# Whole-tower kernel in raw Bass: patch embedding, causal attention and a gated FFN as a software-pipelined five-engine schedule with hand-placed semaphores

A Trainium2 kernel in raw Bass, reviewed for correctness before it was run.

## The reference

~~~python
import numpy as np
import jax
import jax.numpy as jnp
def _softmax(x, axis=-1):
    return jax.nn.softmax(x, axis=axis)
def _gelu(x):
    return jax.nn.gelu(x, approximate=True)
def _silu(x):
    return jax.nn.silu(x)
def _sigmoid(x):
    return jax.nn.sigmoid(x)
def _layernorm(x, axis=-1, eps=1e-05):
    m = jnp.mean(x, axis=axis, keepdims=True)
    v = jnp.var(x, axis=axis, keepdims=True)
    return (x - m) / jnp.sqrt(v + eps)
def _scatter_add(tgt, idx, src, axis=0):
    return tgt.at[idx].add(src)
def _segment_sum(src, seg, n):
    return jax.ops.segment_sum(src, seg, n)
kernel_name = 'mk_vit_tower_d1_tok_img1024_r4_75a554'
def setup_inputs(seed: int=0):
    np.random.seed(seed)
    _w = jnp.asarray
    def _rec_inputs():
        import jax
        import jax.numpy as jnp
        _rk = jax.random.key(seed)
        x = -0.00016672 + 0.999947 * jax.random.normal(jax.random.fold_in(_rk, 1), (64, 3, 224, 224), jnp.float32)
        return x
    x = _rec_inputs()
    def _L0_tok_setup():
        import jax, jax.numpy as jnp
        import numpy as np
        P = 16
        DIM = 256
        CH = 3
        H = W_IMG = 96
        BATCH = 64
        PATCH_DIM = CH * P * P
        def positional_embedding(dim):
            d = dim // 2
            w = jnp.power(10000.0 * jnp.ones(d, dtype=jnp.float32), 2.0 * jnp.arange(d, dtype=jnp.float32) / d)
            sin = jnp.sin(w)
            cos = jnp.cos(w)
            return jnp.stack([sin, cos], axis=1).reshape(-1)
        key = jax.random.key(seed)
        k1, k2, k3 = jax.random.split(key, 3)
        x = jax.random.normal(k1, (BATCH, CH, H, W_IMG), dtype=jnp.float32)
        W = jax.random.normal(k2, (DIM, PATCH_DIM), dtype=jnp.float32) * (1.0 / np.sqrt(PATCH_DIM))
        b = jax.random.normal(k3, (DIM,), dtype=jnp.float32) * 0.02
        return {'x': x, 'W': W, 'b': b}
    _L0_tok_all = _L0_tok_setup()
    _L0_tok_in = {k: v for k, v in _L0_tok_all.items() if k in ('W', 'b')}
    del _L0_tok_all
    def _L0_attn_setup():
        import jax, jax.numpy as jnp
        import numpy as np
        D_MODEL = 256
        SCALE = float(np.sqrt(D_MODEL))
        key = jax.random.key(seed)
        k1, k2, k3 = jax.random.split(key, 3)
        input_data = jax.random.normal(k1, (4, 512, D_MODEL), dtype=jnp.float32)
        qk = jax.random.normal(k2, (D_MODEL, D_MODEL), dtype=jnp.float32) / SCALE
        ov = jax.random.normal(k3, (D_MODEL, D_MODEL), dtype=jnp.float32) / SCALE
        return {'input_data': input_data, 'qk': qk, 'ov': ov}
    _L0_attn_all = _L0_attn_setup()
    _L0_attn_in = {k: v for k, v in _L0_attn_all.items() if k in ('qk', 'ov')}
    del _L0_attn_all
    def _L0_ffn_setup():
        import jax, jax.numpy as jnp
        import numpy as np
        DIM = 256
        def _reference_tuple_inner(x, W_r, W_k, W_v, mu_r, mu_k):
            B, T, C = x.shape
            x_prev = jnp.concatenate([jnp.zeros((B, 1, C), x.dtype), x[:, :-1, :]], axis=1)
            xr = mu_r * x + (1.0 - mu_r) * x_prev
            xk = mu_k * x + (1.0 - mu_k) * x_prev
            r = jax.nn.sigmoid(jnp.einsum('btc,dc->btd', xr, W_r))
            k = jnp.einsum('btc,dc->btd', xk, W_k)
            k_act = jnp.square(jax.nn.relu(k))
            out = r * jnp.einsum('btc,dc->btd', k_act, W_v)
            new_state = x[:, -1, :]
            return (out, new_state)
        key = jax.random.key(seed)
        ks = jax.random.split(key, 6)
        B, T, C = (8, 512, DIM)
        x = jax.random.normal(ks[0], (B, T, C), dtype=jnp.float32)
        s = 1.0 / np.sqrt(C)
        W_r = jax.random.uniform(ks[1], (C, C), jnp.float32, -s, s)
        W_k = jax.random.uniform(ks[2], (C, C), jnp.float32, -s, s)
        W_v = jax.random.uniform(ks[3], (C, C), jnp.float32, -s, s)
        mu_r = jax.random.uniform(ks[4], (C,), jnp.float32)
        mu_k = jax.random.uniform(ks[5], (C,), jnp.float32)
        return {'x': x, 'W_r': W_r, 'W_k': W_k, 'W_v': W_v, 'mu_r': mu_r, 'mu_k': mu_k}
    _L0_ffn_all = _L0_ffn_setup()
    _L0_ffn_in = {k: v for k, v in _L0_ffn_all.items() if k in ('W_r', 'W_k', 'W_v', 'mu_r', 'mu_k')}
    del _L0_ffn_all
    return {'x': x, 'L0_tok_W': _L0_tok_in['W'], 'L0_tok_b': _L0_tok_in['b'], 'L0_attn_qk': _L0_attn_in['qk'], 'L0_attn_ov': _L0_attn_in['ov'], 'L0_ffn_W_r': _L0_ffn_in['W_r'], 'L0_ffn_W_k': _L0_ffn_in['W_k'], 'L0_ffn_W_v': _L0_ffn_in['W_v'], 'L0_ffn_mu_r': _L0_ffn_in['mu_r'], 'L0_ffn_mu_k': _L0_ffn_in['mu_k']}
def reference(x, L0_tok_W, L0_tok_b, L0_attn_qk, L0_attn_ov, L0_ffn_W_r, L0_ffn_W_k, L0_ffn_W_v, L0_ffn_mu_r, L0_ffn_mu_k):
    import jax
    import jax.numpy as jnp
    def _L0_tok_ref(x, W, b):
        import jax, jax.numpy as jnp
        import numpy as np
        P = 16
        DIM = 256
        CH = 3
        H = W_IMG = 96
        BATCH = 64
        PATCH_DIM = CH * P * P
        def positional_embedding(dim):
            d = dim // 2
            w = jnp.power(10000.0 * jnp.ones(d, dtype=jnp.float32), 2.0 * jnp.arange(d, dtype=jnp.float32) / d)
            sin = jnp.sin(w)
            cos = jnp.cos(w)
            return jnp.stack([sin, cos], axis=1).reshape(-1)
        n, c, h_full, w_full = x.shape
        h, w = (h_full // P, w_full // P)
        patches = x.reshape(n, c, h, P, w, P)
        patches = patches.transpose(0, 2, 4, 3, 5, 1)
        patches = patches.reshape(n, h * w, P * P * c)
        y = jnp.einsum('npd,ed->npe', patches, W) + b
        pos = positional_embedding(DIM)
        return y + pos
    def _L0_attn_ref(input_data, qk, ov):
        import jax, jax.numpy as jnp
        import numpy as np
        D_MODEL = 256
        SCALE = float(np.sqrt(D_MODEL))
        S = input_data.shape[1]
        scores = jnp.einsum('bsd,de,bte->bst', input_data, qk, input_data) / SCALE
        causal = jnp.tril(jnp.ones((S, S), dtype=bool))
        scores = jnp.where(causal, scores, -jnp.inf)
        attn = jax.nn.softmax(scores, axis=-1)
        return jnp.einsum('bst,btd,de->bse', attn, input_data, ov)
    def _L0_ffn_ref(x, W_r, W_k, W_v, mu_r, mu_k):
        import jax, jax.numpy as jnp
        import numpy as np
        DIM = 256
        def _reference_tuple_inner(x, W_r, W_k, W_v, mu_r, mu_k):
            B, T, C = x.shape
            x_prev = jnp.concatenate([jnp.zeros((B, 1, C), x.dtype), x[:, :-1, :]], axis=1)
            xr = mu_r * x + (1.0 - mu_r) * x_prev
            xk = mu_k * x + (1.0 - mu_k) * x_prev
            r = jax.nn.sigmoid(jnp.einsum('btc,dc->btd', xr, W_r))
            k = jnp.einsum('btc,dc->btd', xk, W_k)
            k_act = jnp.square(jax.nn.relu(k))
            out = r * jnp.einsum('btc,dc->btd', k_act, W_v)
            new_state = x[:, -1, :]
            return (out, new_state)
        return _reference_tuple_inner(x, W_r, W_k, W_v, mu_r, mu_k)[0]
    h = _L0_tok_ref(x, L0_tok_W, L0_tok_b)
    h = h + _L0_attn_ref(_layernorm(h, axis=-1), L0_attn_qk, L0_attn_ov)
    h = h + _L0_ffn_ref(_layernorm(h, axis=-1), L0_ffn_W_r, L0_ffn_W_k, L0_ffn_W_v, L0_ffn_mu_r, L0_ffn_mu_k)
    return h
_drawn_inputs = setup_inputs
def setup_inputs(seed=0):
    import zlib
    import numpy as np
    out = dict(_drawn_inputs(seed))
    spreads = {}
    factors = {'L0_tok_b': 2.85, 'L0_ffn_W_r': 2.709, 'L0_ffn_mu_r': 8.0}
    for name, (base, spread) in spreads.items():
        noise = np.random.default_rng([zlib.crc32(name.encode()), seed]).standard_normal(out[name].shape)
        drawn = base * np.exp(spread * noise) if base else spread * noise
        out[name] = jnp.asarray(drawn.astype(out[name].dtype))
    for name, factor in factors.items():
        out[name] = (out[name] * factor).astype(out[name].dtype)
    return out
~~~

## The kernel

A first version; none has passed the check yet.

The kernel computes the whole tower block (16×16 patch embedding with position, layernorm plus causal attention, layernorm plus token-shift gated FFN) for 64 images, two images per step. Each step overlaps attention for step s, the FFN front for s-1, the FFN back for s-2, the store for s-3 and the embedding of the unit four steps ahead. The four PSUM tensors give each stream its own pair of banks. Most matmuls split their operands into float32r high and low parts and run three passes to keep near-fp32 accuracy. Semaphores only count up, and a rolled loop of eight steps computes its wait values from the loop variable.

~~~python
from contextlib import ExitStack
import concourse.bass as bass
from concourse import mybir
import numpy as np
F32 = mybir.dt.float32
F32R = mybir.dt.float32r
ALU = mybir.AluOpType
ACT = mybir.ActivationFunctionType
AX = mybir.AxisListType
N, CH, IMG, PS, D = 64, 3, 224, 16, 256
G = IMG // PS
T = G * G
TT = T // 2
PAIR = 2 * T
DC = D // 128
GI = 8
GP = GI * G
GROUPS = N // GI
STEPS = N // 2
SPG = GI // 2
HALF = IMG // 2
UNITS = [(0, 0, 4), (0, 4, 3), (1, 7, 4), (1, 11, 3)]
PC = CH * PS * PS // 128
SCALE = 1.0 / 16.0
EPS = 1e-5
MASKED = -(2.0 ** 126)
LOADS = GI * CH
UNROLL = 2 * SPG
class At:
    def __init__(self, off, base=None):
        self.off, self.base = off, base
    def __add__(self, k):
        return At(self.off + k, self.base)
    def times(self, k, c=0):
        return k * self.off + c if self.base is None else self.base * k + (k * self.off + c)
def reach(eng, sem, value):
    if not isinstance(value, int) or value > 0:
        eng.wait_ge(sem, value)
def block_kernel(nc, x, W, b, qk, ov, Wr, Wk, Wv, mu_r, mu_k, pos, out):
    with ExitStack() as ctx:
        def sb(name, shape, dt=F32):
            return ctx.enter_context(nc.sbuf_tensor(name, shape, dt))
        def ps(name):
            return ctx.enter_context(nc.psum_tensor(name, [128, 2, 512], F32))
        def sem(name):
            return ctx.enter_context(nc.semaphore(name))
        ident = sb("ident", [128, 128])
        mask_f = sb("mask_f", [TT, TT])
        ident_r = sb("ident_r", [TT, TT], F32R)
        mask_r = sb("mask_r", [TT, TT], F32R)
        minus_half = sb("minus_half", [TT, 4])
        bias = sb("bias", [128, DC])
        pos_s = sb("pos_s", [128, DC])
        mur = sb("mur", [128, DC])
        muk = sb("muk", [128, DC])
        WpH, WpL = sb("WpH", [128, PC, D], F32R), sb("WpL", [128, PC, D], F32R)
        qkH, qkL = sb("qkH", [128, DC, D], F32R), sb("qkL", [128, DC, D], F32R)
        ovH, ovL = sb("ovH", [128, DC, D], F32R), sb("ovL", [128, DC, D], F32R)
        WrH, WrL = sb("WrH", [128, DC, D], F32R), sb("WrL", [128, DC, D], F32R)
        WkH, WkL = sb("WkH", [128, DC, D], F32R), sb("WkL", [128, DC, D], F32R)
        WvH, WvL = sb("WvH", [128, DC, D], F32R), sb("WvL", [128, DC, D], F32R)
        pix = sb("pix", [GP, CH * PS, HALF])
        cut = sb("cut", [GP, G // 2, CH * PS * PS])
        patH, patL = sb("patH", [128, PC, 4 * GP], F32R), sb("patL", [128, PC, 4 * GP], F32R)
        hT = [sb(f"hT{g}", [128, DC, GI * T]) for g in range(2)]
        xn = sb("xn", [TT, 4, D])
        xnTH, xnTL = sb("xnTH", [128, DC, PAIR], F32R), sb("xnTL", [128, DC, PAIR], F32R)
        qAH, qAL = sb("qAH", [128, DC, PAIR], F32R), sb("qAL", [128, DC, PAIR], F32R)
        P = sb("P", [TT, 2, 3 * TT])
        PT = sb("PT", [TT, 2, 3 * TT])
        h2T = [sb(f"h2T{k}", [128, DC, PAIR]) for k in range(2)]
        xn2 = sb("xn2", [TT, 4, D])
        x2T = sb("x2T", [128, DC, 2, T + 1])
        dif = sb("dif", [128, DC, PAIR])
        xr, xk = sb("xr", [128, DC, PAIR]), sb("xk", [128, DC, PAIR])
        xrH, xrL = sb("xrH", [128, DC, PAIR], F32R), sb("xrL", [128, DC, PAIR], F32R)
        xkH, xkL = sb("xkH", [128, DC, PAIR], F32R), sb("xkL", [128, DC, PAIR], F32R)
        gate = sb("gate", [128, DC, PAIR])
        kk = sb("kk", [128, DC, PAIR])
        kkH, kkL = sb("kkH", [128, DC, PAIR], F32R), sb("kkL", [128, DC, PAIR], F32R)
        res = [sb(f"res{k}", [TT, 4, D]) for k in range(2)]
        stat = {v: sb(f"stat{v}", [TT, 4, 6]) for v in "XY"}
        mean_gap = {v: sb(f"mean_gap{v}", [TT, 4]) for v in "XY"}
        neg_mean2 = {v: sb(f"neg_mean2{v}", [TT, 4]) for v in "XY"}
        m2_eps = {v: sb(f"m2_eps{v}", [TT, 4]) for v in "XY"}
        var_eps = {v: sb(f"var_eps{v}", [TT, 4]) for v in "XY"}
        neg_mean = {v: sb(f"neg_mean{v}", [TT, 4]) for v in "XY"}
        rstd = {v: sb(f"rstd{v}", [TT, 4]) for v in "XY"}
        shift = {v: sb(f"shift{v}", [TT, 4]) for v in "XY"}
        neg_max = sb("neg_max", [TT, 2, 2])
        exp_bias = sb("exp_bias", [TT, 2, 2])
        row_sum = sb("row_sum", [TT, 2, 2])
        row_inv = sb("row_inv", [TT, 2, 2])
        psX, psY, psT, psZ = ps("psX"), ps("psY"), ps("psT"), ps("psZ")
        raw_p = [h2T[m].rearrange("p c t -> p (c t)")[:, 0:CH * PS * PS] for m in range(2)]
        raw_r, raw_k, raw_v, raw_qk, raw_ov = (
            t.rearrange("p c t -> p (c t)")[:, 0:DC * D].rearrange("p (c e) -> p c e", c=DC)
            for t in (xr, xk, gate, dif, kk))
        s_wp = sem("wp_loaded")
        s_w = sem("weights_loaded")
        s_const = sem("pool_constants")
        s_z0 = sem("memsets")
        s_zero = sem("x2T_zeroed")
        s_var0 = sem("bias_summed")
        s_wt = sem("weights_transposed")
        s_wh = sem("weights_high")
        s_wl = sem("weights_low")
        s_pix = [sem(f"pix_loaded{h}") for h in range(2)]
        s_cut = sem("unit_cut")
        s_zt, s_zh, s_zl = sem("z_transposed"), sem("z_high"), sem("z_low")
        s_zp, s_ze = sem("z_product"), sem("z_tokens")
        s_x1, s_x2, s_x3, s_x4, s_x5, s_x6, s_x7 = (sem(f"x{k}_pe") for k in range(1, 8))
        s_bn = {v: sem(f"bn{v}") for v in "XY"}
        s_ag = {v: sem(f"variance_parts{v}") for v in "XY"}
        s_var = {v: sem(f"var{v}") for v in "XY"}
        s_rstd = {v: sem(f"rstd_done{v}") for v in "XY"}
        s_shift = {v: sem(f"shift_done{v}") for v in "XY"}
        s_norm = {v: sem(f"normed{v}") for v in "XY"}
        s_x2h, s_x2l = sem("xnT_high"), sem("xnT_low")
        s_x3h, s_x3l = sem("q_high"), sem("q_low")
        s_max, s_ebias, s_exp, s_inv, s_prob = (
            sem("neg_max_done"), sem("exp_bias_done"), sem("exp_done"), sem("inverse_done"), sem("probs"))
        s_pt = sem("probsT")
        s_x6h, s_x6l = sem("attended_high"), sem("attended_low")
        s_h2 = sem("h2_done")
        s_y1, s_y2, s_y3r, s_y3k, s_y4, s_y5 = (sem(f"y{k}_pe") for k in ("1", "2", "3r", "3k", "4", "5"))
        s_x2T, s_dif = sem("x2T_done"), sem("dif_done")
        s_xr, s_xk = sem("xr_done"), sem("xk_done")
        s_xrh, s_xkh, s_xrl, s_xkl = sem("xr_high"), sem("xk_high"), sem("xr_low"), sem("xk_low")
        s_tanh, s_relu, s_kk, s_kkh, s_kkl = (
            sem("tanh_done"), sem("relu_done"), sem("square_done"), sem("square_high"), sem("square_low"))
        s_gated, s_sum, s_res = sem("gated"), sem("result_T"), sem("result_tokens")
        s_out = [sem(f"stored{k}") for k in range(2)]
        weight_banks = [(b_, j, (WpH[:, 2 * n:2 * n + 2, :], WpL[:, 2 * n:2 * n + 2, :]))
                        for n, (b_, j) in enumerate(((psX, 0), (psX, 1), (psY, 0)))]
        weight_banks += [(b_, j, (hi[:, :, :], lo[:, :, :])) for (b_, j), (hi, lo) in
                         zip(((psY, 1), (psT, 0), (psT, 1)), ((WrH, WrL), (WkH, WkL), (WvH, WvL)))]
        block = ctx.enter_context(nc.Block())
        def schedule(eng, prologue, step):
            prologue()
            for s in range(SPG):
                step(At(s), s)
            with eng.Fori(0, (GROUPS - 2) * SPG, UNROLL) as base:
                for j in range(UNROLL):
                    step(At(SPG + j, base), SPG + j)
            for s in range(STEPS - SPG, STEPS + 3):
                step(At(s), s)
        def live(s):
            if s.base is not None:
                return True, True, True, True, True
            k = s.off
            return (k < STEPS, k < STEPS - SPG, 1 <= k <= STEPS, 2 <= k <= STEPS + 1, 3 <= k <= STEPS + 2)
        x_rows = x.rearrange("n c (py pi) w -> n py c pi w", pi=PS)
        @block.sync
        def _(sp):
            for m in range(DC):
                sp.dma_start(raw_p[m], W[m * 128:(m + 1) * 128, :]).then_inc(s_wp, 16)
            def load(h, first_image):
                for n in range(GI):
                    for c in range(CH):
                        src = x_rows[bass.ds(first_image + n, 1), :, c, :, h * HALF:(h + 1) * HALF]
                        sp.dma_start(pix[n * G:(n + 1) * G, c * PS:(c + 1) * PS, :],
                                     src.rearrange("n py pi w -> (n py) pi w")).then_inc(s_pix[h], 16)
            load(0, 0)
            for raw, w in ((raw_r, Wr), (raw_k, Wk), (raw_v, Wv), (raw_qk, qk), (raw_ov, ov)):
                sp.dma_start(raw, w.rearrange("(m p) e -> p m e", p=128)).then_inc(s_w, 16)
            sp.wait_ge(s_cut, 2)
            load(1, 0)
            with sp.Fori(1, GROUPS) as g:
                for h in range(2):
                    sp.wait_ge(s_cut, g * SPG + 2 * h)
                    load(h, g * GI)
        @block.gpsimd
        def _(pool):
            def prologue():
                pool.memset(ident[:], 0.0).then_inc(s_z0, 1)
                pool.memset(mask_f[:], 0.0).then_inc(s_z0, 1)
                pool.memset(minus_half[:], -0.5).then_inc(s_const, 1)
                pool.wait_ge(s_z0, 2)
                pool.affine_select(out=ident[:], in_=ident[:], compare_op=ALU.not_equal, fill=1.0,
                                   base=0, pattern=[[-1, 128]], channel_multiplier=1).then_inc(s_const, 1)
                pool.affine_select(out=mask_f[:], in_=mask_f[:], compare_op=ALU.is_ge, fill=MASKED,
                                   base=0, pattern=[[-1, TT]], channel_multiplier=1).then_inc(s_const, 1)
            def rstd_of(v, a):
                if v == "X" and a.base is None and a.off == 0:
                    pool.wait_ge(s_const, 1)
                reach(pool, s_var[v], a.times(1, 1))
                pool.tensor_tensor(rstd[v][:], var_eps[v][:], minus_half[:], ALU.pow).then_inc(s_rstd[v], 1)
                reach(pool, s_rstd[v], a.times(1, 1))
                reach(pool, s_ag[v], a.times(5, 5))
                pool.tensor_tensor(shift[v][:], neg_mean[v][:], rstd[v][:], ALU.mult).then_inc(s_shift[v], 1)
            def step(s, k):
                X, Z, Y12, Y34, Y5 = live(s)
                u = s + -1
                if X:
                    rstd_of("X", s)
                if Y12:
                    rstd_of("Y", u)
                    for c in range(DC):
                        reach(pool, s_x2T, u.times(DC, c + 1))
                        pool.tensor_tensor(dif[:, c, :].rearrange("p (i t) -> p i t", i=2),
                                           x2T[:, c, :, 1:T + 1], x2T[:, c, :, 0:T],
                                           ALU.subtract).then_inc(s_dif, 1)
                    for full, high, low, s_high, s_low in ((xr, xrH, xrL, s_xrh, s_xrl),
                                                           (xk, xkH, xkL, s_xkh, s_xkl)):
                        for c in range(DC):
                            reach(pool, s_high, u.times(DC, c + 1))
                            pool.tensor_tensor(low[:, c, :], full[:, c, :], high[:, c, :].bitcast(F32),
                                               ALU.subtract).then_inc(s_low, 1)
            schedule(pool, prologue, step)
        @block.scalar
        def _(act):
            def copy(o, i):
                return act.activation(o, i, ACT.Copy)
            def patches_high(z, k, c):
                cols = UNITS[k % SPG][2] * GP
                reach(act, s_zt, z.times(PC, c + 1))
                if c == 0:
                    reach(act, s_zp, z.times(DC))
                copy(patH[:, c, 0:cols], psT[:, c % 2, 0:cols]).then_inc(s_zh, 1)
            def tokens(z, k, m):
                _, px, n = UNITS[k % SPG]
                if k % SPG == 0 and m == 0:
                    reach(act, s_h2, z.times(DC, -2 * SPG))
                reach(act, s_zp, z.times(DC, m + 1))
                dst = hT[k // SPG % 2][:, m, :].rearrange("p (r c) -> p c r", c=G)[:, px:px + n, :]
                act.activation(dst, psZ[:, m, 0:n * GP].rearrange("p (c r) -> p c r", c=n),
                               ACT.Identity, bias=bias[:, m:m + 1]).then_inc(s_ze, 1)
            def normed(v, a, src, dst):
                reach(act, s_shift[v], a.times(1, 1))
                for t in range(4):
                    act.activation(dst[:, t, :], src[0:TT, t // 2, (t % 2) * D:(t % 2 + 1) * D], ACT.Identity,
                                   bias=shift[v][:, t:t + 1], scale=rstd[v][:, t:t + 1]).then_inc(s_norm[v], 1)
            def highs(a, s_pe, src, dst, s_done):
                for c in range(DC):
                    reach(act, s_pe, a.times(DC, c + 1))
                    copy(dst[:, c, :], src[:, c, 0:PAIR]).then_inc(s_done, 1)
            def prologue():
                act.dma_start(pos_s[:], pos).then_inc(s_w, 16)
                for dst, src in ((bias, b), (mur, mu_r), (muk, mu_k)):
                    act.dma_start(dst[:], src).then_inc(s_w, 16)
                for n, (bank, j, dst) in enumerate(weight_banks):
                    act.wait_ge(s_wt, n + 1)
                    copy(dst[0], bank[:, j, :].rearrange("p (c e) -> p c e", c=2)).then_inc(s_wh, 1)
                for raw, dst in ((raw_qk, qkH), (raw_ov, ovH)):
                    copy(dst[:], raw).then_inc(s_wh, 1)
                act.wait_ge(s_var0, 1)
                for k in range(SPG):
                    for c in range(PC):
                        patches_high(At(k), k, c)
                    for m in range(DC):
                        tokens(At(k), k, m)
            def step(s, k):
                X, Z, Y12, Y34, Y5 = live(s)
                u, v, w, z = s + -1, s + -2, s + -3, s + SPG
                if Y5:
                    reach(act, s_out[(k - 3) % 2], w.times(8, -8 * ((k - 3) % 2)))
                    for j in range(2):
                        reach(act, s_y5, w.times(2, j + 1))
                        copy(res[(k - 3) % 2][:, 2 * j:2 * j + 2, :],
                             psY[0:TT, j, :].rearrange("p (t d) -> p t d", t=2)).then_inc(s_res, 1)
                if Y34:
                    for c in range(DC):
                        reach(act, s_y3r, v.times(DC, c + 1))
                        act.activation(gate[:, c, :], psY[:, c, 0:PAIR], ACT.Tanh, scale=0.5).then_inc(s_tanh, 1)
                if Y5:
                    reach(act, s_res, w.times(2, 2))
                    dst = out[bass.ds(w.times(1), 1)].rearrange("w t p d -> p (w t) d")
                    act.dma_start(dst, res[(k - 3) % 2][:, :, :]).then_inc(s_out[(k - 3) % 2], 16)
                if Z:
                    for c in range(2):
                        patches_high(z, k, c)
                if X:
                    normed("X", s, psX, xn)
                if Y34:
                    for c in range(DC):
                        reach(act, s_y3k, v.times(DC, c + 1))
                        act.activation(kk[:, c, :], psY[:, c, 0:PAIR], ACT.Relu).then_inc(s_relu, 1)
                if Z:
                    for c in range(2, 4):
                        patches_high(z, k, c)
                if X:
                    highs(s, s_x2, psX, xnTH, s_x2h)
                if Z:
                    for c in range(4, PC):
                        patches_high(z, k, c)
                if Y34:
                    for c in range(DC):
                        reach(act, s_kk, v.times(DC, c + 1))
                        copy(kkH[:, c, :], kk[:, c, :]).then_inc(s_kkh, 1)
                if X:
                    highs(s, s_x3, psX, qAH, s_x3h)
                if Z:
                    tokens(z, k + SPG, 0)
                if X:
                    reach(act, s_ebias, s.times(1, 1))
                    for i in range(2):
                        for q in range(2):
                            lo, hi = (0, TT) if q == 0 else (TT, 3 * TT)
                            act.activation(P[:, i, lo:hi], psX[0:TT, i, lo:hi], ACT.Exp,
                                           bias=exp_bias[:, q, i:i + 1], scale=SCALE,
                                           accum_out=row_sum[:, q, i:i + 1]).then_inc(s_exp, 1)
                if Y12:
                    normed("Y", u, psY, xn2)
                if Z:
                    tokens(z, k + SPG, 1)
                if X:
                    for i in range(2):
                        reach(act, s_x5, s.times(2, i + 1))
                        copy(PT[:, i, :], psX[0:TT, i, 0:3 * TT]).then_inc(s_pt, 1)
                    highs(s, s_x6, psX, qAH, s_x6h)
                if Y12:
                    reach(act, s_xk, u.times(DC))
                    for c in range(DC):
                        reach(act, s_y2, u.times(DC, c + 1))
                        copy(x2T[:, c, :, 1:T + 1],
                             psY[:, c, 0:PAIR].rearrange("p (i t) -> p i t", i=2)).then_inc(s_x2T, 1)
                    for full, high, s_full, s_high in ((xr, xrH, s_xr, s_xrh), (xk, xkH, s_xk, s_xkh)):
                        for c in range(DC):
                            reach(act, s_full, u.times(DC, c + 1))
                            copy(high[:, c, :], full[:, c, :]).then_inc(s_high, 1)
            schedule(act, prologue, step)
            for k in range(2):
                act.wait_ge(s_out[k], 16 * (STEPS // 2))
        @block.vector
        def _(dve):
            def low(o, full, high):
                return dve.tensor_tensor(o, full, high.bitcast(F32), ALU.subtract)
            def cut_unit(z, k):
                h, px, n = UNITS[k % SPG]
                if k % 2 == 0:
                    reach(dve, s_pix[h], (z + -(k % SPG)).times(16 * LOADS // SPG, 16 * LOADS))
                reach(dve, s_zt, z.times(PC, -PC))
                first = px - h * G // 2
                dve.tensor_copy(cut[:, first:first + n, :].rearrange("p n (r q) -> p n r q", q=PS),
                                pix[:, :, first * PS:(first + n) * PS].rearrange("p r (n q) -> p n r q", q=PS)
                                ).then_inc(s_cut, 1)
            def patches_low(z, k, c):
                cols = UNITS[k % SPG][2] * GP
                reach(dve, s_zh, z.times(PC, c + 1))
                low(patL[:, c, 0:cols], psT[:, c % 2, 0:cols], patH[:, c, 0:cols]).then_inc(s_zl, 1)
            def statistics(v, a, s_pe, src):
                for t in range(4):
                    reach(dve, s_pe, a.times(2, t // 2 + 1))
                    dve.bn_stats(stat[v][:, t, :], src[0:TT, t // 2, (t % 2) * D:(t % 2 + 1) * D]).then_inc(s_bn[v], 1)
                mean_e, m2_e, mean_o, m2_o = (stat[v][:, :, j] for j in (1, 2, 4, 5))
                reach(dve, s_bn[v], a.times(4, 4))
                dve.tensor_tensor(mean_gap[v][:], mean_e, mean_o, ALU.subtract).then_inc(s_ag[v], 1)
                dve.scalar_tensor_tensor(neg_mean2[v][:], mean_e, -1.0, mean_o, ALU.mult, ALU.subtract
                                         ).then_inc(s_ag[v], 1)
                dve.scalar_tensor_tensor(m2_eps[v][:], m2_e, D * EPS, m2_o, ALU.add, ALU.add
                                         ).then_inc(s_ag[v], 1)
                reach(dve, s_ag[v], a.times(5, 1))
                dve.scalar_tensor_tensor(mean_gap[v][:], mean_gap[v][:], 0.25, mean_gap[v][:], ALU.mult, ALU.mult
                                         ).then_inc(s_ag[v], 1)
                reach(dve, s_ag[v], a.times(5, 2))
                dve.tensor_scalar_mul(neg_mean[v][:], neg_mean2[v][:], 0.5).then_inc(s_ag[v], 1)
                reach(dve, s_ag[v], a.times(5, 4))
                dve.scalar_tensor_tensor(var_eps[v][:], m2_eps[v][:], 1.0 / D, mean_gap[v][:], ALU.mult, ALU.add
                                         ).then_inc(s_var[v], 1)
            def lows(a, s_high, src, dst, s_done):
                for c in range(DC):
                    reach(dve, s_high, a.times(DC, c + 1))
                    low(dst[1][:, c, :], src[:, c, 0:PAIR], dst[0][:, c, :]).then_inc(s_done, 1)
            def prologue():
                dve.memset(x2T[:, :, :, 0:1], 0.0).then_inc(s_zero, 1)
                dve.wait_ge(s_w, 16 * 9)
                dve.tensor_tensor(bias[:], bias[:], pos_s[:], ALU.add).then_inc(s_var0, 1)
                dve.wait_ge(s_const, 3)
                dve.tensor_copy(ident_r[:], ident[0:TT, 0:TT]).then_inc(s_wl, 1)
                dve.tensor_copy(mask_r[:], mask_f[:]).then_inc(s_wl, 1)
                for n, (bank, j, dst) in enumerate(weight_banks):
                    dve.wait_ge(s_wh, n + 1)
                    low(dst[1], bank[:, j, :].rearrange("p (c e) -> p c e", c=2), dst[0]).then_inc(s_wl, 1)
                for n, (raw, high, lo) in enumerate(((raw_qk, qkH, qkL), (raw_ov, ovH, ovL))):
                    dve.wait_ge(s_wh, len(weight_banks) + n + 1)
                    low(lo[:], raw, high[:]).then_inc(s_wl, 1)
                for k in range(SPG):
                    cut_unit(At(k), k)
                    for c in range(PC):
                        patches_low(At(k), k, c)
            def step(s, k):
                X, Z, Y12, Y34, Y5 = live(s)
                u, v, z = s + -1, s + -2, s + SPG
                if X:
                    statistics("X", s, s_x1, psX)
                if Z:
                    cut_unit(z, k)
                    for c in range(2):
                        patches_low(z, k, c)
                if Y34:
                    for c in range(DC):
                        reach(dve, s_relu, v.times(DC, c + 1))
                        dve.tensor_tensor(kk[:, c, :], psY[:, c, 0:PAIR], kk[:, c, :], ALU.mult).then_inc(s_kk, 1)
                if Z:
                    for c in range(2, 4):
                        patches_low(z, k, c)
                if X:
                    lows(s, s_x2h, psX, (xnTH, xnTL), s_x2l)
                if Z:
                    for c in range(4, PC):
                        patches_low(z, k, c)
                if X:
                    lows(s, s_x3h, psX, (qAH, qAL), s_x3l)
                if Y34:
                    lows(v, s_kkh, kk, (kkH, kkL), s_kkl)
                if Y12:
                    statistics("Y", u, s_y1, psY)
                if X:
                    reach(dve, s_x4, s.times(2, 2))
                    for q in range(2):
                        lo, hi = (0, TT) if q == 0 else (TT, 3 * TT)
                        dve.tensor_reduce(neg_max[:, q, :], psX[0:TT, :, lo:hi], axis=AX.X, op=ALU.max,
                                          negate=True).then_inc(s_max, 1)
                    reach(dve, s_max, s.times(2, 2))
                    dve.tensor_scalar_mul(exp_bias[:], neg_max[:], SCALE).then_inc(s_ebias, 1)
                    reach(dve, s_exp, s.times(4, 4))
                    dve.reciprocal(row_inv[:], row_sum[:]).then_inc(s_inv, 1)
                    reach(dve, s_inv, s.times(1, 1))
                    for i in range(2):
                        for q in range(2):
                            lo, hi = (0, TT) if q == 0 else (TT, 3 * TT)
                            dve.tensor_scalar_mul(P[:, i, lo:hi], P[:, i, lo:hi],
                                                  row_inv[:, q, i:i + 1]).then_inc(s_prob, 1)
                def gated(c):
                    reach(dve, s_y4, v.times(DC, c + 1))
                    dve.scalar_tensor_tensor(gate[:, c, :], gate[:, c, :], 1.0, psY[:, c, 0:PAIR],
                                             ALU.add, ALU.mult).then_inc(s_gated, 1)
                if Y34:
                    gated(0)
                if X:
                    lows(s, s_x6h, psX, (qAH, qAL), s_x6l)
                if Y34:
                    gated(1)
                    for c in range(DC):
                        reach(dve, s_gated, v.times(DC, c + 1))
                        dve.scalar_tensor_tensor(gate[:, c, :], gate[:, c, :], 0.5, h2T[k % 2][:, c, :],
                                                 ALU.mult, ALU.add).then_inc(s_sum, 1)
                if X:
                    for c in range(DC):
                        reach(dve, s_sum, v.times(DC, c + 1))
                        reach(dve, s_x7, s.times(DC, c + 1))
                        at = k % SPG * PAIR
                        dve.tensor_tensor(h2T[k % 2][:, c, :], psX[:, c, 0:PAIR],
                                          hT[k // SPG % 2][:, c, at:at + PAIR], ALU.add).then_inc(s_h2, 1)
                if Y12:
                    for c in range(DC):
                        reach(dve, s_dif, u.times(DC, c + 1))
                        for mu, o, s_low, s_done in ((mur, xr, s_xrl, s_xr), (muk, xk, s_xkl, s_xk)):
                            reach(dve, s_low, u.times(DC))
                            dve.scalar_tensor_tensor(o[:, c, :].rearrange("p (i t) -> p i t", i=2),
                                                     dif[:, c, :].rearrange("p (i t) -> p i t", i=2),
                                                     mu[:, c:c + 1], x2T[:, c, :, 0:T],
                                                     ALU.mult, ALU.add).then_inc(s_done, 1)
            schedule(dve, prologue, step)
        @block.tensor
        def _(pe):
            def three_pass(o, weights, data, first=True, last=True):
                (wh, wl), (dh, dl) = weights, data
                pe.matmul(o, wh, dh, start=first, stop=False)
                pe.matmul(o, wl, dh, start=False, stop=False)
                return pe.matmul(o, wh, dl, start=False, stop=last)
            def project(a, o, weights, data, s_done, ms=range(DC)):
                (wh, wl), (dh, dl) = weights, data
                for m in ms:
                    e = slice(m * 128, (m + 1) * 128)
                    for c in range(DC):
                        mm = three_pass(o[:, m, 0:PAIR], (wh[:, c, e], wl[:, c, e]), (dh[:, c, :], dl[:, c, :]),
                                        c == 0, c == DC - 1)
                    mm.then_inc(s_done, 1)
            def to_tokens(o, src, off, s_done):
                for t in range(4):
                    for c in range(DC):
                        at = off + t * TT
                        mm = pe.transpose(o[0:TT, t // 2, (t % 2) * D + c * 128:(t % 2) * D + (c + 1) * 128],
                                          src[:, c, at:at + TT], ident[:])
                    if t % 2 == 1:
                        mm.then_inc(s_done, 1)
            def to_features(o, src, s_done):
                for c in range(DC):
                    for t in range(4):
                        mm = pe.transpose(o[:, c, t * TT:(t + 1) * TT], src[:, t, c * 128:(c + 1) * 128],
                                          ident[0:TT, 0:TT])
                    mm.then_inc(s_done, 1)
            def patches(z, k, chunks):
                h, px, n = UNITS[k % SPG]
                for c in chunks:
                    if c == 0:
                        reach(pe, s_cut, z.times(1, 1))
                    reach(pe, s_zl, z.times(PC, c - 1))
                    for j in range(n):
                        mm = pe.transpose(psT[:, c % 2, j * GP:(j + 1) * GP],
                                          cut[:, px - h * G // 2 + j, c * 128:(c + 1) * 128],
                                          ident[0:GP, 0:GP])
                    mm.then_inc(s_zt, 1)
            def embed(z, k, m, chunks):
                cols = UNITS[k % SPG][2] * GP
                for c in chunks:
                    if m == 0:
                        reach(pe, s_zl, z.times(PC, c + 1))
                    if c == 0:
                        reach(pe, s_ze, z.times(DC, m - 1))
                    e = slice(m * 128, (m + 1) * 128)
                    mm = three_pass(psZ[:, m, 0:cols], (WpH[:, c, e], WpL[:, c, e]),
                                    (patH[:, c, 0:cols], patL[:, c, 0:cols]), c == 0, c == PC - 1)
                    if c == PC - 1:
                        mm.then_inc(s_zp, 1)
            def prologue():
                pe.wait_ge(s_const, 3)
                pe.wait_ge(s_wp, 16 * DC)
                for n in range(PC // 2):
                    bank, j, _ = weight_banks[n]
                    for i in range(2):
                        c = 2 * n + i
                        first = c // 2 + c % 2 * CH * 128
                        for m in range(DC):
                            mm = pe.transpose(bank[:, j, i * D + m * 128:i * D + (m + 1) * 128],
                                              raw_p[m][:, first:first + CH * 127 + 1:CH], ident[:])
                    mm.then_inc(s_wt, 1)
                pe.wait_ge(s_w, 16 * 9)
                for n, raw in enumerate((raw_r, raw_k, raw_v)):
                    bank, j, _ = weight_banks[PC // 2 + n]
                    for c in range(DC):
                        for m in range(DC):
                            mm = pe.transpose(bank[:, j, c * D + m * 128:c * D + (m + 1) * 128],
                                              raw[:, m, c * 128:(c + 1) * 128], ident[:])
                    mm.then_inc(s_wt, 1)
                pe.wait_ge(s_wl, 2 + len(weight_banks) + 2)
                for k in range(SPG):
                    patches(At(k), k, range(PC))
                    for m in range(DC):
                        embed(At(k), k, m, range(PC))
            def step(s, k):
                X, Z, Y12, Y34, Y5 = live(s)
                u, v, w, z = s + -1, s + -2, s + -3, s + SPG
                if X:
                    if k % SPG == 0:
                        reach(pe, s_ze, s.times(DC, DC * SPG))
                    reach(pe, s_h2, s.times(DC))
                    to_tokens(psX, hT[k // SPG % 2], k % SPG * PAIR, s_x1)
                if Y5:
                    reach(pe, s_x2T, w.times(DC, 2 * DC) if Y34 else DC * STEPS)
                    reach(pe, s_sum, w.times(DC, DC))
                    to_tokens(psY, gate, 0, s_y5)
                if Y34:
                    reach(pe, s_res, v.times(2))
                    reach(pe, s_x2T, v.times(DC, DC))
                    reach(pe, s_xrl, v.times(DC, DC))
                    project(v, psY, (WrH, WrL), (xrH, xrL), s_y3r)
                if Z:
                    patches(z, k, (0, 1))
                if Y34:
                    reach(pe, s_tanh, v.times(DC, DC))
                    reach(pe, s_xkl, v.times(DC, DC))
                    project(v, psY, (WkH, WkL), (xkH, xkL), s_y3k)
                if Z:
                    patches(z, k, (2, 3))
                if X:
                    reach(pe, s_norm["X"], s.times(4, 4))
                    to_features(psX, xn, s_x2)
                if Z:
                    patches(z, k, (4, 5))
                    embed(z, k, 0, (0, 1, 2))
                if X:
                    reach(pe, s_x2l, s.times(DC, DC))
                    project(s, psX, (qkH, qkL), (xnTH, xnTL), s_x3)
                if Y12:
                    reach(pe, s_kk, u.times(DC))
                    reach(pe, s_h2, u.times(DC, DC))
                    to_tokens(psY, h2T[(k - 1) % 2], 0, s_y1)
                if Z:
                    embed(z, k, 0, (3, 4, 5))
                if X:
                    reach(pe, s_x3l, s.times(DC, DC))
                    for i in range(2):
                        for q in range(2):
                            o = psX[0:TT, i, (0 if q == 0 else TT):(TT if q == 0 else 3 * TT)]
                            qs = slice(i * T + q * TT, i * T + (q + 1) * TT)
                            ks = slice(i * T, i * T + (q + 1) * TT)
                            for c in range(DC):
                                three_pass(o, (qAH[:, c, qs], qAL[:, c, qs]), (xnTH[:, c, ks], xnTL[:, c, ks]),
                                           c == 0, False)
                            mm = pe.matmul(o[:, q * TT:(q + 1) * TT], ident_r[:], mask_r[:], start=False, stop=True)
                        mm.then_inc(s_x4, 1)
                if Z:
                    embed(z, k, 1, range(PC))
                if X:
                    for i in range(2):
                        reach(pe, s_prob, s.times(4, 4))
                        for j in range(3):
                            mm = pe.transpose(psX[0:TT, i, j * TT:(j + 1) * TT], P[:, i, j * TT:(j + 1) * TT],
                                              ident[0:TT, 0:TT])
                        mm.then_inc(s_x5, 1)
                if Y34:
                    reach(pe, s_norm["Y"], u.times(4, 4) if Y12 else 4 * STEPS)
                    reach(pe, s_kkl, v.times(DC, DC))
                    project(v, psY, (WvH, WvL), (kkH, kkL), s_y4, [0])
                if X:
                    reach(pe, s_pt, s.times(2, 2))
                    for m in range(DC):
                        e = slice(m * 128, (m + 1) * 128)
                        for i in range(2):
                            pe.matmul(psX[:, m, i * T:(i + 1) * T], xn[:, 2 * i, e], PT[:, i, 0:T],
                                      start=True, stop=False)
                            mm = pe.matmul(psX[:, m, i * T + TT:(i + 1) * T], xn[:, 2 * i + 1, e],
                                           PT[:, i, T:3 * TT], start=False, stop=True)
                        mm.then_inc(s_x6, 1)
                if Y34:
                    project(v, psY, (WvH, WvL), (kkH, kkL), s_y4, [1])
                if X:
                    reach(pe, s_x6l, s.times(DC, DC))
                    project(s, psX, (ovH, ovL), (qAH, qAL), s_x7)
                if Y12:
                    reach(pe, s_norm["Y"], u.times(4, 4))
                    reach(pe, s_gated, u.times(DC))
                    to_features(psY, xn2, s_y2)
            schedule(pe, prologue, step)
def position_columns():
    d = D // 2
    e = np.float32(2.0) * np.arange(d, dtype=np.float32) / np.float32(d)
    w = np.power(10000.0, e.astype(np.float64)).astype(np.float32).astype(np.float64)
    pos = np.stack([np.sin(w), np.cos(w)], axis=1).reshape(-1).astype(np.float32)
    return np.ascontiguousarray(pos.reshape(DC, 128).T)
_INS = ["x", "L0_tok_W", "L0_tok_b", "L0_attn_qk", "L0_attn_ov", "L0_ffn_W_r", "L0_ffn_W_k", "L0_ffn_W_v",
        "L0_ffn_mu_r", "L0_ffn_mu_k"]
def kernel(**inputs):
    import concourse.bacc as bacc
    from concourse.bass_utils import run_bass_kernel_spmd
    nc = bacc.Bacc("TRN2", target_bir_lowering=False, num_devices=1)
    arrays = {f"in_{name}": np.ascontiguousarray(inputs[name]) for name in _INS}
    for name in ("L0_tok_b", "L0_ffn_mu_r", "L0_ffn_mu_k"):
        arrays[f"in_{name}"] = np.ascontiguousarray(arrays[f"in_{name}"].reshape(DC, 128).T)
    arrays["in_pos"] = position_columns()
    args = [nc.dram_tensor(n, a.shape, mybir.dt.from_np(a.dtype), kind="ExternalInput").ap()
            for n, a in arrays.items()]
    args.append(nc.dram_tensor("out", (STEPS, 4, TT, D), F32, kind="ExternalOutput").ap())
    block_kernel(nc, *args)
    r = run_bass_kernel_spmd(nc, [arrays], core_ids=[0])
    return r.results[0]["out"].reshape(N, T, D)
~~~

## The check

The check is the build for the chip, then a run in the instruction-level simulator with its race detector on. The run must end, and the outputs must be finite and agree with the reference within bounds. The ways it can end:

A. it passes
B. a data race: two accesses to the same memory (SBUF, PSUM or DRAM) that nothing orders, a PSUM bank conflict among them
C. a semaphore race: a wait that different increments can meet, or an increment or clear that is not ordered with a wait and can change what the wait sees
D. deadlock or hang: instructions wait on each other for ever, whether the build finds the cycle, the simulator stops, or the run times out
E. NaN or inf turns up in an output or on the way
F. wrong values: finite, but they differ from the reference by more than the check allows
G. a read of memory that was never written or still holds another tile's data, or an access out of bounds
H. the build refuses the kernel: no space, an operand or instruction that the hardware rules do not allow, or a check of the builder such as low-precision accumulation
I. the chip stops the program with an error

## The review, before the run

**Space.** The SBUF tensors sum to about 202,100 bytes per partition. The largest are `pix`, `cut` and the `patH`/`patL` pair at 21,504 each, and the two `hT` at 25,088 together. The Trainium skill's SBUF page leaves about 208 KiB (212,992) usable, so this fits. Four `[128, 2, 512]` fp32 PSUM tensors fill exactly eight banks. There are 73 semaphores.

**Embedding.**
- `pix` is reloaded after `s_cut` reaches `g * SPG + 2 * h`. DVE waits for 384(g+1) on `s_pix[h]`, the full total of 24 DMAs per group.
- `reach(dve, s_zt, z.times(PC, -PC))` covers only units up to z-2. Adjacent units use disjoint `cut` slots (0–3 and 4–6), so this suffices.
- `psT` chunk c waits for `s_zl` 6z+c-1, which is the low part of chunk c-2 in the same bank. `psZ` waits for 2z+m-1 on `s_ze`.
- `hT` reuse waits for `s_h2` 2z-8, the last read by group g-2.
- The stride-3 weight slice starts at `c // 2 + c % 2 * CH * 128`. It matches the (pi, pj, c) patch order and ends at 767 at most.

**psX.** The order is tokens, features, q, scores, probsT, attended, ov. Each rewrite waits for the last reader of both banks: `s_norm` 4s+4, `s_x2l`, `s_x3l`, `s_prob`, `s_pt`, `s_x6l`, then `s_h2` 2s in the next step. While PE fills bank 1, ACT or DVE reads only bank 0.

**psY.** The order is y5, y3r, y3k, y1, y4, y2. Its gates are `s_x2T` 2s-2, `s_res` 2v, `s_tanh`, `s_kk` 2u, `s_norm["Y"]` and `s_gated` 2u. The tail replaces values that would never arrive: at k=34 `w.times(DC, 2 * DC)` would be 66, and `DC * STEPS` = 64 is used. At k=33 the norm wait is 128.

**SBUF reuse.** `h2T[k % 2]` is rewritten after `s_sum` of s-2. `x2T` waits for `s_xk` 2u. `dif` is ordered through that same wait. `xr`/`xk` wait for the Pool low counts. `res` waits for 8w-8(w%2), the right number of earlier stores. The `x2T` zero column has no direct wait on `s_zero`, but a later DVE `s_var["Y"]` precedes every reader. Same-engine reads after writes all carry waits (among them `s_bn`, `s_ag` 5a+1/2/4, `s_max`, `s_inv`, `s_gated`).

**Deadlock.** Walking one steady step through PE, ACT, DVE and Pool finds every wait met by an earlier item of the same step or by the previous step. Steps 0–3 and 28–34 also close. The loop covers steps 4–27 in three trips of eight, so all parities hold.

**Arithmetic.** `bn_stats` halves combine as (m2e+m2o)/256 + 0.25·gap² + eps, which is right if slots 2 and 5 hold count times variance. `mask_r` is finite at -2^126, so its exponent argument gives 0. Token shift, tanh-form sigmoid and k·relu(k) match the reference. In the attended product, the second image's `start=True` clears only written bits of a finished group, as the Trainium skill's PSUM page describes.

**Least trust.**
- `position_columns`: w reaches about 8.7e7, where one fp32 ulp is 8 radians. A one-ulp difference from the reference's fp32 power would change that sine and cosine completely. Rounding a float64 power is the best match for an accurate fp32 power.
- Accumulation groups that put `stop=True` on only part of their columns (the mask matmul and the second attended matmul). This is harmless by the chip rules, but a stricter group check might object.
- Builder acceptance of Pool `ALU.pow`, of float32r output from Pool, and of the size-1 merge `(n py)`.

No unordered access was found.

A 57%, B 7%, C 3%, D 4%, E 2%, F 11%, G 4%, H 10%, I 2%.

Forecast: A.

## The result

The version passed the check.

## Why

The version passed. No earlier try and no run with a part left out is shown, so what follows is a reading of the code, and every slip named below was not run.

**PSUM reuse.** `psX` serves seven products per step. Each rewrite waits for its last reader: `reach(pe, s_h2, s.times(DC))` before the tokens, then `s_norm["X"]`, `s_x2l`, `s_x3l`, `s_prob`, `s_pt` and `s_x6l`. The low-part waits cover ACT too, since DVE's `lows` first waits for the matching high. Waiting for `s_x2h` instead of `s_x2l` would let PE overwrite the bank while DVE still subtracts from it.

**`psY` across four steps.** Before y3r, PE waits for `reach(pe, s_res, v.times(2))`, which is 2(w+1), both token copies of step w. Before y1 it waits for `s_kk` at 2u, the second reader of y3k. Before y2 it waits for `s_gated` at 2u. At the `s_res` or `s_gated` wait, a count two lower would let PE write before the current readers finish; the `s_kk` wait is also covered, while attention still runs, by the earlier `s_x2l` wait, which DVE raises after `kk`.

**The tail.** At k = 34, `w.times(DC, 2 * DC)` is 66, while `s_x2T` ends at 64. The branch `DC * STEPS` asks for 64. At k = 33 the norm wait is 128, not 132. Without these branches PE would wait for ever.

**The rolled loop.** `Fori(0, 24, 8)` makes three trips over steps 4 to 27. Eight steps are two groups, so `k % 2`, `k % SPG` and `k // SPG % 2` hold on every trip. An unroll of 4 would keep the step parity but break the `hT` slot choice.

**Input buffers.** `pix` is a single buffer. SP reloads it only after `s_cut` reaches `g * SPG + 2 * h`, and DVE waits for 384(g+1), the full sum of 24 loads per half and group. No partial count is used. `cut` waits for `s_zt` at 6z-6. That covers units to z-2 and is enough because unit z-1 uses other columns. `hT` waits for `s_h2` at 2z-8, the last read of group g-2.

**Zeroed column.** `s_zero` is raised and never awaited. Every reader comes after a later DVE increment (`s_var["Y"]`), so the order rests on DVE finishing in program order. The race detector accepted this.

**Accumulation bits.** In the attended product, image 0's two matmuls finish before image 1's `start=True` clears the bank's bits, so only bits of finished sums are lost. Issuing both starts first would let image 0's second matmul overwrite the upper half of its sum instead of adding to it.

**Numbers.** The largest position angle is about 8.7e7, where one fp32 step is 8. `position_columns` takes the power in float64 and rounds once. The pass shows agreement within bounds, not by what margin. It likewise bears out the `bn_stats` slot reading, the partial `stop=True` groups, Pool `pow` and float32r output from Pool, without showing any of them alone.

## On a chip

The pass does not show how the chip rounds float32r, on which the high and low split rests, nor how accurate Pool `pow` is there; nothing shown settles either. The Trainium skill's ScalarE page measures `exp` off by up to 165 ULP on trn2, and whether the simulator models that error is not shown. The order of the `x2T` zero column rests on DVE finishing in program order, since no wait names `s_zero`.

## The review in hindsight

The forecast of A was right. What carried it was naming the last reader before each reuse. The review named that wait for every `psX` and `psY` rewrite, with the count for six of the thirteen, and it checked the tail values that would never have arrived (66 against 64 for `s_x2T`).

It found the one increment without a waiter, `s_zero`, and closed it by the later `s_var["Y"]` instead of calling it a race. It should have said that this needs DVE to complete in order.

Three places were left thinner than the rest. "Walking one steady step through PE, ACT, DVE and Pool finds every wait met" states an outcome without listing the waits, so a reader cannot repeat it. The `bn_stats` layout was left as an "if", and the float32r precision of the split was not examined. The pass covers these last two in the simulator, but the review did not establish them.

Its doubts about `position_columns`, the partial `stop=True` groups and builder acceptance were placed sensibly. None of them came true.

## What to carry to other kernels

In a software-pipelined kernel with semaphores that only count up, write each buffer's last reader as a number of increments and compare it with the wait before the next write, in the first steps, on every loop trip and in the tail. In the tail, look for waits on stages that no longer run.
Check that the unroll is a multiple of every slot period used in the body.
When several accumulation groups share a PSUM bank, check that each is finished before the next `start=True`, because that clears the written bits of the whole bank in the quadrants it touches.
